# A change to a kernel

A Trainium2 kernel in Tile. Each change is traced through the code before it is run; then its result is given, and at the end why.

## The reference

~~~python
import numpy as np
import jax
import jax.numpy as jnp
def _softmax(x, axis=-1):
    return jax.nn.softmax(x, axis=axis)
def _gelu(x):
    return jax.nn.gelu(x, approximate=True)
def _silu(x):
    return jax.nn.silu(x)
def _sigmoid(x):
    return jax.nn.sigmoid(x)
def _layernorm(x, axis=-1, eps=1e-5):
    m = jnp.mean(x, axis=axis, keepdims=True)
    v = jnp.var(x, axis=axis, keepdims=True)
    return (x - m) / jnp.sqrt(v + eps)
def _scatter_add(tgt, idx, src, axis=0):
    return tgt.at[idx].add(src)
def _segment_sum(src, seg, n):
    return jax.ops.segment_sum(src, seg, n)
kernel_name = 'mk_adj_preln_d2_adj_512_f6270d'
def setup_inputs(seed: int = 0):
    np.random.seed(seed)
    _w = jnp.asarray
    def _rec_inputs():
        import jax
        import jax.numpy as jnp
        _gk = jax.random.key(seed)
        x = -0.0002928 + 1 * jax.random.normal(jax.random.fold_in(_gk, 1), (4096, 512), jnp.float32)
        _a = jax.random.bernoulli(jax.random.fold_in(_gk, 2), 0.00390625, (4096, 4096))
        _a = jnp.logical_or(_a, jnp.swapaxes(_a, -1, -2))
        _a = jnp.logical_or(_a, jnp.eye(4096, dtype=bool))
        _af = _a.astype(jnp.float32)
        _af = _af * jax.random.uniform(jax.random.fold_in(_gk, 3), (4096, 4096), jnp.float32, 0.05, 1)
        adj = _af
        return x, adj
    x, adj = _rec_inputs()
    def _L0_gnn_setup():
        import jax, jax.numpy as jnp
        import numpy as np
        N = 8192
        DIN = 512
        DOUT = 512
        key = jax.random.key(seed)
        k1, k2, k3 = jax.random.split(key, 3)
        x = jax.random.normal(k1, (N, DIN), dtype=jnp.float32)
        adj = jax.random.uniform(k2, (N, N), dtype=jnp.float32)
        W = jax.random.normal(k3, (DIN, DOUT), dtype=jnp.float32) * (1.0 / np.sqrt(DIN))
        b = jnp.zeros((DOUT,), dtype=jnp.float32)
        return {'x': x, 'adj': adj, 'W': W, 'b': b}
    _L0_gnn_all = _L0_gnn_setup()
    _L0_gnn_in = {k: v for k, v in _L0_gnn_all.items() if k in ('W', 'b', )}
    del _L0_gnn_all
    def _L1_gnn_setup():
        import jax, jax.numpy as jnp
        import numpy as np
        ALPHA = 0.2
        NEG_INF = -1000000000000.0
        key = jax.random.key(seed)
        k1, k2, k3, k4, k5 = jax.random.split(key, 5)
        N, F = (4096, 512)
        inp = jax.random.normal(k1, (N, F), dtype=jnp.float32)
        adj = jax.random.randint(k2, (N, N), 0, 2).astype(jnp.float32)
        W = jax.random.normal(k3, (F, F), dtype=jnp.float32) * (1.414 / np.sqrt(F))
        a = jax.random.normal(k4, (2 * F, 1), dtype=jnp.float32) * 0.05
        wtrans = jax.random.normal(k5, (2 * F, F), dtype=jnp.float32) * (1.414 / np.sqrt(1.5 * F))
        return {'inp': inp, 'adj': adj, 'W': W, 'a': a, 'wtrans': wtrans}
    _L1_gnn_all = _L1_gnn_setup()
    _L1_gnn_in = {k: v for k, v in _L1_gnn_all.items() if k in ('W', 'a', 'wtrans', )}
    del _L1_gnn_all
    return {
        "x": x,
        "adj": adj,
        "L0_gnn_W": _L0_gnn_in["W"],
        "L0_gnn_b": _L0_gnn_in["b"],
        "L1_gnn_W": _L1_gnn_in["W"],
        "L1_gnn_a": _L1_gnn_in["a"],
        "L1_gnn_wtrans": _L1_gnn_in["wtrans"],
    }
def reference(x, adj, L0_gnn_W, L0_gnn_b, L1_gnn_W, L1_gnn_a, L1_gnn_wtrans):
    import jax
    import jax.numpy as jnp
    def _L0_gnn_ref(x, adj, W, b):
        import jax, jax.numpy as jnp
        import numpy as np
        N = 8192
        DIN = 512
        DOUT = 512
        rowsum = adj.sum(axis=1)
        d_inv_sqrt = jnp.where(rowsum > 0, rowsum ** (-0.5), 0.0)
        normalized_adj = d_inv_sqrt[:, None] * adj * d_inv_sqrt[None, :]
        support = normalized_adj @ x
        out = support @ W + b
        return jax.nn.relu(out)
    def _L1_gnn_ref(inp, adj, W, a, wtrans):
        import jax, jax.numpy as jnp
        import numpy as np
        ALPHA = 0.2
        NEG_INF = -1000000000000.0
        F_out = W.shape[1]
        h = inp @ W
        Wh1 = h @ a[:F_out, :]
        Wh2 = h @ a[F_out:, :]
        e = jax.nn.leaky_relu(Wh1 + Wh2.T, ALPHA)
        mask = adj > 0
        attention = jax.nn.softmax(jnp.where(mask, e, NEG_INF), axis=1)
        negative_attention = -jax.nn.softmax(jnp.where(mask, -e, NEG_INF), axis=1)
        h_prime = attention @ inp
        h_prime_negative = negative_attention @ inp
        h_prime_double = jnp.concatenate([h_prime, h_prime_negative], axis=1)
        new_h_prime = h_prime_double @ wtrans
        return jax.nn.elu(new_h_prime)
    h = jnp.maximum(_layernorm(x, axis=-1), 0.0)
    x = x + _L0_gnn_ref(h, adj, L0_gnn_W, L0_gnn_b)
    h = jnp.maximum(_layernorm(x, axis=-1), 0.0)
    x = x + _L1_gnn_ref(h, adj, L1_gnn_W, L1_gnn_a, L1_gnn_wtrans)
    return x
~~~

## The kernel

This version passes the check below. Lines that stand in the diff are not repeated here, as marked.

~~~python
from contextlib import ExitStack
import concourse.bass as bass
import concourse.tile as tile
from concourse import bass_isa, mybir
from concourse._compat import with_exitstack
# ... lines 6 to 11 stand in the diff
PSUM = bass.MemoryType.PSUM
DRAM = bass.MemoryType.DRAM
P = 128
IB = 512
# ... lines 16 to 241 stand in the diff
        def make_rows(b):
            def tile_of(pool, tag):
                return pool.tile([P, IB], F32, tag=tag, name=f"{tag}_{b}")
            s_ps = bank(f"s_ps{b}")
            for it in range(NT):
                k = b * NT + it
                s_bc = small.tile([P, P], F32, tag="s_bc", name=f"s_bc{k}")
                nc.vector.tensor_scalar(s_bc, ones, s_all[:, k : k + 1], None, ALU.mult)
                nc.tensor.transpose(s_ps[:, it * P : (it + 1) * P], s_bc, ident)
            s = tile_of(tmp, "s")
            nc.scalar.copy(s, s_ps)
            top = [tile_of(tmp, f"top{g}") for g in range(2)]
            for g in range(2):
                nc.gpsimd.partition_all_reduce(
                    top[g], run_max[b][g], P, bass_isa.ReduceOp.max
                )
            a1, b1, a2, b2 = (tile_of(rows, n) for n in ("a1", "b1", "a2", "b2"))
            slope = a1
            nc.vector.tensor_scalar(
                slope, top[0], 0.5 * NEG, 1.0 - ALPHA, ALU.is_lt, ALU.mult
            )
            z = top[0]
            nc.vector.tensor_tensor(z, top[0], s, ALU.add)
            nc.vector.scalar_tensor_tensor(slope, slope, ALPHA, z, ALU.add, ALU.mult)
            nc.vector.tensor_tensor(z, z, slope, ALU.max)
            nc.vector.tensor_tensor(a1, s, z, ALU.subtract)
            nc.vector.scalar_tensor_tensor(b1, s, ALPHA, z, ALU.mult, ALU.subtract)
            z = top[1]
            nc.vector.tensor_tensor(z, s, top[1], ALU.subtract)
            nc.vector.scalar_tensor_tensor(z, z, ALPHA, z, ALU.mult, ALU.max)
            nc.vector.tensor_tensor(a2, z, s, ALU.subtract)
            nc.vector.scalar_tensor_tensor(b2, s, -ALPHA, z, ALU.mult, ALU.add)
            row[b] = ((a1, b1), (a2, b2))
        def weights_tile(b, g, j):
            a_row, b_row = row[b][g]
            p = p_pool.tile([P, IB], F32, tag="p", name=f"p{b}_{g}_{j}")
            bias = (t_all, nt_all)[g]
            nc.scalar.activation(p, a_row, AF.Identity, bias=bias[:, j : j + 1])
            nc.vector.scalar_tensor_tensor(
                p,
                b_row,
                t02_all[:, j : j + 1],
                p,
                (ALU.add, ALU.subtract)[g],
                (ALU.max, ALU.min)[g],
            )
            nc.vector.scalar_tensor_tensor(
                p, nm[b, j // 2][:, j % 2, :], NEG, p, ALU.mult, ALU.add
            )
            nc.scalar.activation(p, p, AF.Exp)
            return p
        def inverse_sums(b, g, total):
            cs = bank(f"cs{b}_{g}")
            for it in range(NT):
                nc.tensor.matmul(
                    cs[:, it : it + 1],
                    total[:, it * P : (it + 1) * P],
                    ones[:, 0:1],
                    start=True,
                    stop=True,
                )
            rl = small.tile([P, NT], F32, tag=f"rl{g}", name=f"rl{b}_{g}")
            nc.vector.reciprocal(rl, cs[:, 0:NT])
            if g:
                nc.vector.tensor_scalar(rl, rl, -1.0, None, ALU.mult)
            return rl
        def finish1(b, u, rl0, total1):
            rl = (rl0, inverse_sums(b, 1, total1))
            for it in range(NT):
                j = b * NT + it
                x1 = work.tile([P, F], F32, tag="x1", name=f"x1_{j}")
                nc.gpsimd.dma_start(out=x1, in_=x1_dram[j])
                pg = [bank(f"o1_{j}_{g}") for g in range(2)]
                for g in range(2):
                    for c in range(FC):
                        nc.tensor.matmul(
                            pg[g],
                            u[g][:, c, it * P : (it + 1) * P],
                            wt_sb[:, g * FC + c, :],
                            start=c == 0,
                            stop=c == FC - 1,
                        )
                y = work.tile([P, F], F32, tag="y", name=f"y1_{j}")
                nc.vector.tensor_scalar(y, pg[0], rl[0][:, it : it + 1], None, ALU.mult)
                nc.vector.scalar_tensor_tensor(
                    y, pg[1], rl[1][:, it : it + 1], y, ALU.mult, ALU.add
                )
                e = work.tile([P, F], F32, tag="e", name=f"e{j}")
                nc.vector.tensor_scalar(e, y, 0.0, None, ALU.min)
                nc.scalar.activation(e, e, AF.Exp)
# ... lines 332 to 337 stand in the diff
            u, total, rl0 = {}, {}, None
            for g in range(2):
                acc = [bank(f"u{b}_{g}_{c}") for c in range(FC)]
                total[g] = small.tile([P, IB], F32, tag=f"tot{g}", name=f"tot{b}_{g}", bufs=1)
                for j in range(NJ):
                    step = g * NJ + j
                    if b + 1 < NB:
                        if step % 3 == 0 and step // 3 < NP:
                            max_unit(b + 1, step // 3)
                        if step == 3 * NP + 2:
                            make_rows(b + 1)
                    if g == 0 and j == 3 and pending is not None:
                        finish1(*pending)
                    if g == 1 and j == 4:
                        rl0 = inverse_sums(b, 0, total[0])
                    p = weights_tile(b, g, j)
                    for c in range(FC):
                        nc.tensor.matmul(
                            acc[c],
                            inp[j][:, c * P : (c + 1) * P],
                            p,
                            start=j == 0,
                            stop=j == NJ - 1,
                        )
                    if j == 0:
                        nc.gpsimd.tensor_copy(total[g], p)
                    else:
                        nc.gpsimd.tensor_tensor(total[g], total[g], p, ALU.add)
                u[g] = u_pool.tile([P, FC, IB], F32, tag=f"u{g}", name=f"u_sb{b}_{g}")
                for c in range(FC):
                    if c % 2:
                        nc.vector.tensor_copy(u[g][:, c, :], acc[c])
                    else:
# ... lines 371 to 376 stand in the diff
    from concourse.bass_utils import run_bass_kernel_spmd
    n, f = x.shape
    arrays = {
        "in_x": x,
        "in_adj": adj,
        "in_adj_t": adj.T,
        "in_w0": L0_gnn_W,
        "in_b0": L0_gnn_b.reshape(1, f),
        "in_w1_t": L1_gnn_W.T,
        "in_a": L1_gnn_a.reshape(-1, P).T,
        "in_wtrans": L1_gnn_wtrans,
    }
    arrays = {k: np.ascontiguousarray(v) for k, v in arrays.items()}
    nc = bacc.Bacc("TRN2", target_bir_lowering=False, num_devices=1)
    args = [
        nc.dram_tensor(k, v.shape, mybir.dt.from_np(v.dtype), kind="ExternalInput").ap()
        for k, v in arrays.items()
    ]
    args.append(nc.dram_tensor("out", (n, f), F32, kind="ExternalOutput").ap())
    with tile.TileContext(nc) as tc:
        gcn_gat_kernel(tc, *args)
    r = run_bass_kernel_spmd(nc, [arrays], core_ids=[0])
    return r.results[0]["out"]
~~~

## The check

Each version is built for the chip and then run in the instruction-level simulator with its race detector on. The run must end, and the outputs must be finite and agree with the reference within bounds. A version can fail by a data race, a semaphore race, a deadlock, NaN or inf, wrong values, a read of memory that it has not written, or a refusal by the build. The simulator fills memory that was never written with NaN and refuses most reads of bytes that still belong to an earlier tile. Tile gives a tile its slot at its first write; tiles of one tag take their slots in the order in which the code first writes them, while other ready work may be reordered; a deadlock over slots is found when the kernel is built.

## Change 1, to the kernel above

~~~diff
--- before.py
+++ after.py
@@ -6,6 +6,9 @@
 from concourse.masks import make_identity
 F32 = mybir.dt.float32
 U8 = mybir.dt.uint8
+U16 = mybir.dt.uint16
+I32 = mybir.dt.int32
+BF16 = mybir.dt.bfloat16
 AF = mybir.ActivationFunctionType
 ALU = mybir.AluOpType
 AX = mybir.AxisListType
@@ -16,226 +19,69 @@
 EPS = 1e-5
 ALPHA = 0.2
 NEG = -1e12
+RB = 64
+WB = 16
+NQ = 4
+CAP = 480
+ROW_T = 512
+ROW_W = 528
+ROW = 560
+MAXS = 40.0
 TINY = 2.0**-110
-@with_exitstack
-def gcn_gat_kernel(
-    ctx: ExitStack,
-    tc: tile.TileContext,
-    x: bass.AP,
-    adj: bass.AP,
-    adj_t: bass.AP,
-    w0: bass.AP,
-    b0: bass.AP,
-    w1_t: bass.AP,
-    a_cols: bass.AP,
-    wtrans: bass.AP,
-    out: bass.AP,
+def dense_layer1(
+    tc, adj_t, wtrans, out, x1_dram, table, s_all, t_all, ident, ones, load_adj_t, bank
 ):
     nc = tc.nc
-    N, F = x.shape
-    NJ = N // P
+    N, F = out.shape
+    NJ, NB, NT, FC = N // P, N // IB, IB // P, F // P
     NP = NJ // 2
-    NB = N // IB
-    NT = IB // P
-    FC = F // P
-    RC = N // 4
-    const = ctx.enter_context(tc.tile_pool(name="const", bufs=1))
-    inp_pool = ctx.enter_context(tc.tile_pool(name="inp", bufs=1))
-    nm_even = ctx.enter_context(tc.tile_pool(name="nm_even", bufs=1))
-    ain = ctx.enter_context(tc.tile_pool(name="ain", bufs=4))
-    mrow = ctx.enter_context(tc.tile_pool(name="mrow", bufs=1))
-    qpool = ctx.enter_context(tc.tile_pool(name="q", bufs=2))
-    ps = ctx.enter_context(tc.tile_pool(name="ps", bufs=8, space=PSUM))
-    dram = ctx.enter_context(tc.tile_pool(name="dram", bufs=1, space=DRAM))
-    def bank(name):
-        return ps.tile([P, 512], F32, tag="ps", name=name)
-    ident = const.tile([P, P], F32, name="ident")
-    make_identity(nc, ident)
-    ones = const.tile([P, P], F32, name="ones")
-    nc.gpsimd.memset(ones, 1.0)
-    d_all = const.tile([P, NJ], F32, name="d_all")
-    s_all = const.tile([P, NJ], F32, name="s_all")
-    t_all = const.tile([P, NJ], F32, name="t_all")
-    nt_all = const.tile([P, NJ], F32, name="nt_all")
-    t02_all = const.tile([P, NJ], F32, name="t02_all")
-    inp = [inp_pool.tile([P, F], F32, tag=f"inp{j}", name=f"inp{j}") for j in range(NJ)]
-    x1_dram = [dram.tile([P, F], F32, tag=f"x1d{j}", name=f"x1d{j}") for j in range(NJ)]
+    QJ, QR = NJ // NQ, N // NQ + 1
     nm = {}
     run_max = {}
-    def load_adj_t(b, jp):
-        at = ain.tile([P, 2, IB], F32, tag="ain", name=f"at{b}_{jp}")
-        nc.sync.dma_start(
-            out=at,
-            in_=adj_t[jp * 2 * P : (jp + 1) * 2 * P, b * IB : (b + 1) * IB].rearrange(
-                "(c p) i -> p c i", p=P
-            ),
-        )
-        return at
-    def make_mask(pool, b, jp, at):
-        m = pool.tile([P, 2, IB], U8, tag=f"nm{jp}", name=f"nm{b}_{jp}")
-        nc.vector.tensor_scalar(m, at, 0.0, None, ALU.is_le)
-        nm[b, jp] = m
-    def fold_max(b, j):
-        m = nm[b, j // 2][:, j % 2, :]
-        if j == 0:
-            run_max[b] = [
-                mrow.tile([P, IB], F32, tag=f"run{g}", name=f"run{g}_{b}") for g in range(2)
-            ]
-        for g, bias in enumerate((t_all, nt_all)):
-            r = run_max[b][g]
-            q = r if j == 0 else qpool.tile([P, IB], F32, tag="q", name=f"q{b}_{j}_{g}")
-            nc.scalar.activation(q, m, AF.Identity, bias=bias[:, j : j + 1], scale=NEG)
-            if j:
-                nc.vector.tensor_tensor(r, r, q, ALU.max)
-    def rstd_of(pool, mv, extra, name):
-        v = pool.tile([P, 2], F32, tag="rv", name=f"rv{name}")
-        nc.vector.tensor_scalar(v[:, 0:1], mv[:, 1:2], EPS, None, ALU.add)
-        n = 1
-        if extra is not None:
-            nc.vector.tensor_scalar(v[:, 1:2], extra, TINY, None, ALU.max)
-            n = 2
-        r = pool.tile([P, 2], F32, tag="rr", name=f"rr{name}")
-        nc.vector.reciprocal(r[:, :n], v[:, :n])
-        nc.scalar.activation(r[:, :n], r[:, :n], AF.Sqrt)
-        return r
-    def mean_var(pool, xt, name):
-        st = pool.tile([P, 6], F32, tag="st", name=f"st{name}")
-        nc.vector.bn_stats(st, xt)
-        mv = pool.tile([P, 2], F32, tag="mv", name=f"mv{name}")
-        nc.vector.bn_aggr(mv, st)
-        return mv
-    with tc.tile_pool(name="hd", bufs=1) as hd_pool, tc.tile_pool(
-        name="w0", bufs=1
-    ) as w0_pool, tc.tile_pool(name="sup", bufs=1) as sup_pool, tc.tile_pool(
-        name="work0", bufs=2
-    ) as work, tc.tile_pool(name="small0", bufs=4) as small:
-        w0_sb = w0_pool.tile([P, FC, F], F32, name="w0_sb")
-        b_bc = w0_pool.tile([P, F], F32, name="b_bc")
-        wa_bc = [w0_pool.tile([P, F], F32, tag=f"wa{g}", name=f"wa{g}") for g in range(2)]
-        hd = {}
-        def load_weights():
-            nc.scalar.dma_start(out=w0_sb, in_=w0.rearrange("(c p) f -> p c f", p=P))
-            b_row = small.tile([1, F], F32, tag="b_row", name="b_row", bufs=1)
-            nc.scalar.dma_start(out=b_row, in_=b0)
-            nc.gpsimd.partition_broadcast(b_bc, b_row)
-            a_sb = small.tile([P, 2 * FC], F32, tag="a_sb", name="a_sb", bufs=1)
-            nc.scalar.dma_start(out=a_sb, in_=a_cols)
-            acc = [bank(f"wa_ps{g}") for g in range(2)]
-            for c in range(FC):
-                wt_c = work.tile([P, F], F32, tag="xt", name=f"w1t{c}")
-                nc.scalar.dma_start(out=wt_c, in_=w1_t[c * P : (c + 1) * P, :])
-                for g in range(2):
-                    a_bc = small.tile([P, P], F32, tag="a_bc", name=f"a_bc{g}_{c}", bufs=2)
-                    k = g * FC + c
-                    nc.vector.tensor_scalar(a_bc, ones, a_sb[:, k : k + 1], None, ALU.mult)
-                    nc.tensor.matmul(acc[g], a_bc, wt_c, start=c == 0, stop=c == FC - 1)
-            for g in range(2):
-                nc.scalar.copy(wa_bc[g], acc[g])
-        def prepare(j):
-            xt = work.tile([P, F], F32, tag="xt", name=f"xt{j}")
-            nc.scalar.dma_start(out=xt, in_=x[j * P : (j + 1) * P, :])
-            part = small.tile([P, 4], F32, tag="part", name=f"part{j}")
-            for c in range(4):
-                ar = ain.tile([P, RC], F32, tag="ain", name=f"ar{j}_{c}")
-                nc.sync.dma_start(
-                    out=ar, in_=adj[j * P : (j + 1) * P, c * RC : (c + 1) * RC]
-                )
-                if c % 2:
-                    nc.scalar.activation(ar, ar, AF.Identity, accum_out=part[:, c : c + 1])
-                else:
-                    nc.vector.tensor_reduce(part[:, c : c + 1], ar, AX.X, ALU.add)
-            rs = small.tile([P, 1], F32, tag="rs", name=f"rs{j}")
-            nc.vector.tensor_reduce(rs, part, AX.X, ALU.add)
-            mv = mean_var(small, xt, f"a{j}")
-            r = rstd_of(small, mv, rs, f"a{j}")
-            pos = small.tile([P, 1], F32, tag="pos", name=f"pos{j}")
-            nc.vector.tensor_scalar(pos, rs, 0.0, None, ALU.is_gt)
-            d = d_all[:, j : j + 1]
-            nc.vector.tensor_tensor(d, r[:, 1:2], pos, ALU.mult)
-            h = hd_pool.tile([P, F], F32, tag=f"hd{j}", name=f"hd{j}")
-            nc.vector.tensor_scalar(h, xt, mv[:, 0:1], r[:, 0:1], ALU.subtract, ALU.mult)
-            nc.vector.tensor_scalar(h, h, 0.0, d, ALU.max, ALU.mult)
-            hd[j] = h
-        def finish0(b, sup):
-            for it in range(NT):
-                j = b * NT + it
-                po = bank(f"o0_{j}")
-                for c in range(FC):
-                    nc.tensor.matmul(
-                        po,
-                        sup[:, c, it * P : (it + 1) * P],
-                        w0_sb[:, c, :],
-                        start=c == 0,
-                        stop=c == FC - 1,
-                    )
-                xt = work.tile([P, F], F32, tag="xt", name=f"xr{j}")
-                nc.gpsimd.dma_start(out=xt, in_=x[j * P : (j + 1) * P, :])
-                y = work.tile([P, F], F32, tag="y", name=f"y0_{j}")
-                nc.vector.scalar_tensor_tensor(
-                    y, po, d_all[:, j : j + 1], b_bc, ALU.mult, ALU.add
-                )
-                nc.vector.scalar_tensor_tensor(y, y, 0.0, xt, ALU.max, ALU.add)
-                nc.gpsimd.dma_start(out=x1_dram[j], in_=y)
-                mv = mean_var(small, y, f"b{j}")
-                r = rstd_of(small, mv, None, f"b{j}")
-                nc.vector.tensor_scalar(
-                    inp[j], y, mv[:, 0:1], r[:, 0:1], ALU.subtract, ALU.mult
-                )
-                nc.scalar.activation(inp[j], inp[j], AF.Relu)
-                for g, vec in enumerate((s_all, t_all)):
-                    prod = qpool.tile([P, F], F32, tag="q", name=f"prod{j}_{g}")
-                    nc.vector.tensor_tensor(prod, inp[j], wa_bc[g], ALU.mult)
-                    nc.vector.tensor_reduce(vec[:, j : j + 1], prod, AX.X, ALU.add)
-                tj = t_all[:, j : j + 1]
-                nc.vector.tensor_scalar(nt_all[:, j : j + 1], tj, -1.0, None, ALU.mult)
-                nc.vector.tensor_scalar(t02_all[:, j : j + 1], tj, ALPHA, None, ALU.mult)
-                fold_max(0, j)
-        pending = None
-        for b in range(NB):
-            acc = [bank(f"sup{b}_{c}") for c in range(FC)]
-            for jp in range(NP):
-                if b == 0:
-                    prepare(2 * jp)
-                    prepare(2 * jp + 1)
-                at = load_adj_t(b, jp)
-                if b == 0:
-                    make_mask(nm_even, b, jp, at)
-                for jj in range(2):
-                    j = 2 * jp + jj
-                    for c in range(FC):
-                        nc.tensor.matmul(
-                            acc[c],
-                            hd[j][:, c * P : (c + 1) * P],
-                            at[:, jj, :],
-                            start=j == 0,
-                            stop=j == NJ - 1,
-                        )
-                if b == 0 and jp == 1:
-                    load_weights()
-                if jp == 1 and pending is not None:
-                    finish0(*pending)
-            sup = sup_pool.tile([P, FC, IB], F32, tag="sup", name=f"sup_sb{b}")
-            for c in range(FC):
-                if c % 2:
-                    nc.vector.tensor_copy(sup[:, c, :], acc[c])
-                else:
-                    nc.scalar.copy(sup[:, c, :], acc[c])
-            pending = (b, sup)
-        finish0(*pending)
-    with tc.tile_pool(name="nm_odd", bufs=1) as nm_odd, tc.tile_pool(
-        name="wt", bufs=1
-    ) as wt_pool, tc.tile_pool(name="rows", bufs=2) as rows, tc.tile_pool(
-        name="tmp", bufs=1
-    ) as tmp, tc.tile_pool(name="p", bufs=6) as p_pool, tc.tile_pool(
-        name="u", bufs=1
-    ) as u_pool, tc.tile_pool(name="work1", bufs=2) as work, tc.tile_pool(
-        name="small1", bufs=2
-    ) as small:
+    with tc.tile_pool(name="inp", bufs=1) as inp_pool, tc.tile_pool(
+        name="nm_even", bufs=1
+    ) as nm_even, tc.tile_pool(name="nm_odd", bufs=1) as nm_odd, tc.tile_pool(
+        name="ain1", bufs=2
+    ) as ain, tc.tile_pool(name="mrow", bufs=1) as mrow, tc.tile_pool(
+        name="q", bufs=2
+    ) as qpool, tc.tile_pool(name="wt", bufs=1) as wt_pool, tc.tile_pool(
+        name="rows", bufs=1
+    ) as rows, tc.tile_pool(name="tmp", bufs=1) as tmp, tc.tile_pool(
+        name="p", bufs=3
+    ) as p_pool, tc.tile_pool(name="u", bufs=1) as u_pool, tc.tile_pool(
+        name="work1", bufs=1
+    ) as work, tc.tile_pool(name="small1", bufs=2) as small:
+        nt_all = small.tile([P, NJ], F32, tag="nt_all", name="nt_all", bufs=1)
+        nc.vector.tensor_scalar(nt_all, t_all, -1.0, None, ALU.mult)
+        t02_all = small.tile([P, NJ], F32, tag="t02_all", name="t02_all", bufs=1)
+        nc.vector.tensor_scalar(t02_all, t_all, ALPHA, None, ALU.mult)
+        inp = []
+        for j in range(NJ):
+            h = inp_pool.tile([P, F], F32, tag=f"inp{j}", name=f"inp{j}")
+            row = j // QJ * QR + j % QJ * P
+            nc.gpsimd.dma_start(out=h, in_=table[row : row + P, :F])
+            inp.append(h)
+        def make_mask(pool, b, jp, at):
+            m = pool.tile([P, 2, IB], U8, tag=f"nm{jp}", name=f"nm{b}_{jp}")
+            nc.vector.tensor_scalar(m, at, 0.0, None, ALU.is_le)
+            nm[b, jp] = m
+        def fold_max(b, j):
+            m = nm[b, j // 2][:, j % 2, :]
+            if j == 0:
+                run_max[b] = [
+                    mrow.tile([P, IB], F32, tag=f"run{g}", name=f"run{g}_{b}") for g in range(2)
+                ]
+            for g, bias in enumerate((t_all, nt_all)):
+                r = run_max[b][g]
+                q = r if j == 0 else qpool.tile([P, IB], F32, tag="q", name=f"q{b}_{j}_{g}")
+                nc.scalar.activation(q, m, AF.Identity, bias=bias[:, j : j + 1], scale=NEG)
+                if j:
+                    nc.vector.tensor_tensor(r, r, q, ALU.max)
         wt_sb = wt_pool.tile([P, 2 * FC, F], F32, name="wt_sb")
         nc.scalar.dma_start(out=wt_sb, in_=wtrans.rearrange("(c p) f -> p c f", p=P))
         row = {}
         def max_unit(b, jp):
-            at = load_adj_t(b, jp)
+            at = load_adj_t(ain, b, jp)
             make_mask(nm_odd if b % 2 else nm_even, b, jp, at)
             for jj in range(2):
                 fold_max(b, 2 * jp + jj)
@@ -332,6 +178,8 @@
                 nc.vector.scalar_tensor_tensor(y, y, 0.0, x1, ALU.max, ALU.add)
                 nc.vector.scalar_tensor_tensor(e, e, -1.0, y, ALU.add, ALU.add)
                 nc.gpsimd.dma_start(out=out[j * P : (j + 1) * P, :], in_=e)
+        for jp in range(NP):
+            max_unit(0, jp)
         make_rows(0)
         pending = None
         for b in range(NB):
@@ -371,6 +219,466 @@
                         nc.scalar.copy(u[g][:, c, :], acc[c])
             pending = (b, u, rl0, total[1])
         finish1(*pending)
+@with_exitstack
+def gcn_gat_kernel(
+    ctx: ExitStack,
+    tc: tile.TileContext,
+    x: bass.AP,
+    adj: bass.AP,
+    adj_t: bass.AP,
+    w0: bass.AP,
+    b0: bass.AP,
+    w1_t: bass.AP,
+    a_cols: bass.AP,
+    wtrans: bass.AP,
+    out: bass.AP,
+):
+    nc = tc.nc
+    N, F = x.shape
+    NJ = N // P
+    NP = NJ // 2
+    NB = N // IB
+    NT = IB // P
+    FC = F // P
+    RC = N // 4
+    NR = N // RB
+    NH = NR // 2
+    QN = N // NQ
+    QJ = NJ // NQ
+    QR = QN + 1
+    NK = NQ * CAP // P
+    WPR = RB // WB
+    RPT = NR // NQ
+    const = ctx.enter_context(tc.tile_pool(name="const", bufs=1))
+    ps = ctx.enter_context(tc.tile_pool(name="ps", bufs=8, space=PSUM))
+    dram = ctx.enter_context(tc.tile_pool(name="dram", bufs=1, space=DRAM))
+    def bank(name):
+        return ps.tile([P, 512], F32, tag="ps", name=name)
+    ident = const.tile([P, P], F32, name="ident")
+    make_identity(nc, ident)
+    ident16 = const.tile([P, P], BF16, name="ident16")
+    nc.vector.tensor_copy(ident16, ident)
+    ones = const.tile([P, P], F32, name="ones")
+    nc.gpsimd.memset(ones, 1.0)
+    d_all = const.tile([P, NJ], F32, name="d_all")
+    s_all = const.tile([P, NJ], F32, name="s_all")
+    t_all = const.tile([P, NJ], F32, name="t_all")
+    s_bc = const.tile([P, N], F32, name="s_bc")
+    wts = const.tile([P, WB], U16, name="wts")
+    for k in range(WB):
+        nc.gpsimd.memset(wts[:, k : k + 1], 1 << k)
+    base = const.tile([P, 1], F32, name="base")
+    for q in range(NQ):
+        nc.gpsimd.memset(base[q * NH : (q + 1) * NH, :], float(q * QR + QN))
+    sign = const.tile([P, 1], F32, name="sign")
+    nc.gpsimd.memset(sign[:RB, :], 1.0)
+    nc.gpsimd.memset(sign[RB:, :], -1.0)
+    keys1 = const.tile([P, QN], F32, name="keys1")
+    count = const.tile([P, 2], F32, name="count")
+    lst1 = const.tile([P, CAP], F32, name="lst1")
+    idx = [const.tile([P, NH, NK], I32, name=f"idx{g}") for g in range(2)]
+    x1_dram = [dram.tile([P, F], F32, tag=f"x1d{j}", name=f"x1d{j}") for j in range(NJ)]
+    table = [dram.tile([NQ * QR, ROW], F32, tag=f"table{g}", name=f"table{g}") for g in range(NQ)]
+    lst_dram = [dram.tile([NH, NQ, CAP], I32, tag=f"ld{g}", name=f"ld{g}") for g in range(2)]
+    def rows_of(g, q):
+        return table[g][q * QR : q * QR + QN, :].rearrange("(k p) c -> p k c", p=P)
+    def load_adj_t(pool, b, jp):
+        at = pool.tile([P, 2, IB], F32, tag="ain", name=f"at{b}_{jp}")
+        nc.sync.dma_start(
+            out=at,
+            in_=adj_t[jp * 2 * P : (jp + 1) * 2 * P, b * IB : (b + 1) * IB].rearrange(
+                "(c p) i -> p c i", p=P
+            ),
+        )
+        return at
+    def list_round(keys, lst, r):
+        top = lst[:, 8 * r : 8 * r + 8]
+        nc.vector.max(top, keys)
+        if r + 1 < CAP // 8:
+            nc.vector.match_replace(keys, top, keys, 0.0)
+    def finish_list(g, lst):
+        li = const.tile([P, CAP], I32, tag="li", name=f"li{g}", bufs=1)
+        nc.vector.tensor_scalar(li, lst, -1.0, base, ALU.mult, ALU.add)
+        for q in range(NQ):
+            nc.sync.dma_start(out=lst_dram[g][:, q, :], in_=li[q * NH : (q + 1) * NH, :])
+        nc.sync.dma_start(
+            out=idx[g], in_=lst_dram[g].rearrange("b q n -> b (q n)").rearrange("b (p k) -> p b k", k=NK)
+        )
+    def mean_var(pool, xt, name):
+        st = pool.tile([P, 6], F32, tag="st", name=f"st{name}")
+        nc.vector.bn_stats(st, xt)
+        mv = pool.tile([P, 2], F32, tag="mv", name=f"mv{name}")
+        nc.vector.bn_aggr(mv, st)
+        return mv
+    def rstd_of(pool, mv, extra, name):
+        v = pool.tile([P, 2], F32, tag="rv", name=f"rv{name}")
+        nc.vector.tensor_scalar(v[:, 0:1], mv[:, 1:2], EPS, None, ALU.add)
+        n = 1
+        if extra is not None:
+            nc.vector.tensor_scalar(v[:, 1:2], extra, TINY, None, ALU.max)
+            n = 2
+        r = pool.tile([P, 2], F32, tag="rr", name=f"rr{name}")
+        nc.vector.reciprocal(r[:, :n], v[:, :n])
+        nc.scalar.activation(r[:, :n], r[:, :n], AF.Sqrt)
+        return r
+    with tc.tile_pool(name="hd", bufs=1) as hd_pool, tc.tile_pool(
+        name="w0", bufs=1
+    ) as w0_pool, tc.tile_pool(name="ain", bufs=5) as ain, tc.tile_pool(
+        name="sup", bufs=1
+    ) as sup_pool, tc.tile_pool(name="bits", bufs=2) as bits_pool, tc.tile_pool(
+        name="work0", bufs=2
+    ) as work, tc.tile_pool(name="small0", bufs=4) as small, tc.tile_pool(
+        name="list", bufs=1
+    ) as list_pool:
+        rank = list_pool.tile([P, QN], F32, name="rank")
+        nc.gpsimd.iota(
+            rank, [[-1, QN]], base=QN, channel_multiplier=0, allow_small_or_imprecise_dtypes=True
+        )
+        flags = [list_pool.tile([P, QJ, NQ, NH], F32, name=f"flags{g}") for g in range(2)]
+        keys = [list_pool.tile([P, QN], F32, name="keys0"), keys1]
+        lst = [list_pool.tile([P, CAP], F32, name="lst0"), lst1]
+        w0_sb = w0_pool.tile([P, FC, F], F32, name="w0_sb")
+        b_bc = w0_pool.tile([P, F], F32, name="b_bc")
+        wa_bc = [w0_pool.tile([P, F], F32, tag=f"wa{g}", name=f"wa{g}") for g in range(2)]
+        zero = w0_pool.tile([NQ, ROW], F32, name="zero")
+        nc.gpsimd.memset(zero, 0.0)
+        for g in range(NQ):
+            nc.gpsimd.dma_start(
+                out=table[g].rearrange("(q r) c -> q r c", r=QR)[:, QN, :], in_=zero
+            )
+        hd = {}
+        words = {}
+        def make_keys(g):
+            kp = ps.tile([P, QN], BF16, tag="ps", name=f"kp{g}")
+            bits = list_pool.tile([P, QJ, NQ, NH], BF16, tag="flag16", name=f"flag16_{g}")
+            nc.vector.tensor_scalar(bits, flags[g], 0.0, None, ALU.is_gt)
+            for k in range(QJ):
+                nc.tensor.transpose(
+                    kp[:, k * P : (k + 1) * P], bits[:, k].rearrange("p q b -> p (q b)"), ident16
+                )
+            nc.vector.tensor_reduce(count[:, g : g + 1], kp, AX.X, ALU.add)
+            nc.vector.tensor_tensor(keys[g], kp, rank, ALU.mult)
+        def load_weights():
+            nc.scalar.dma_start(out=w0_sb, in_=w0.rearrange("(c p) f -> p c f", p=P))
+            b_row = small.tile([1, F], F32, tag="b_row", name="b_row", bufs=1)
+            nc.scalar.dma_start(out=b_row, in_=b0)
+            nc.gpsimd.partition_broadcast(b_bc, b_row)
+            a_sb = small.tile([P, 2 * FC], F32, tag="a_sb", name="a_sb", bufs=1)
+            nc.scalar.dma_start(out=a_sb, in_=a_cols)
+            acc = [bank(f"wa_ps{g}") for g in range(2)]
+            for c in range(FC):
+                wt_c = work.tile([P, F], F32, tag="xt", name=f"w1t{c}")
+                nc.scalar.dma_start(out=wt_c, in_=w1_t[c * P : (c + 1) * P, :])
+                for g in range(2):
+                    a_bc = small.tile([P, P], F32, tag="a_bc", name=f"a_bc{g}_{c}", bufs=2)
+                    k = g * FC + c
+                    nc.vector.tensor_scalar(a_bc, ones, a_sb[:, k : k + 1], None, ALU.mult)
+                    nc.tensor.matmul(acc[g], a_bc, wt_c, start=c == 0, stop=c == FC - 1)
+            for g in range(2):
+                nc.scalar.copy(wa_bc[g], acc[g])
+        def prepare(j):
+            xt = work.tile([P, F], F32, tag="xt", name=f"xt{j}")
+            nc.scalar.dma_start(out=xt, in_=x[j * P : (j + 1) * P, :])
+            part = small.tile([P, 4], F32, tag="part", name=f"part{j}")
+            for c in range(4):
+                ar = ain.tile([P, RC], F32, tag="ain", name=f"ar{j}_{c}")
+                nc.sync.dma_start(
+                    out=ar, in_=adj[j * P : (j + 1) * P, c * RC : (c + 1) * RC]
+                )
+                if c != 1:
+                    nc.scalar.activation(ar, ar, AF.Identity, accum_out=part[:, c : c + 1])
+                else:
+                    nc.vector.tensor_reduce(part[:, c : c + 1], ar, AX.X, ALU.add)
+            rs = small.tile([P, 1], F32, tag="rs", name=f"rs{j}")
+            nc.vector.tensor_reduce(rs, part, AX.X, ALU.add)
+            mv = mean_var(small, xt, f"a{j}")
+            r = rstd_of(small, mv, rs, f"a{j}")
+            pos = small.tile([P, 1], F32, tag="pos", name=f"pos{j}")
+            nc.vector.tensor_scalar(pos, rs, 0.0, None, ALU.is_gt)
+            d = d_all[:, j : j + 1]
+            nc.vector.tensor_tensor(d, r[:, 1:2], pos, ALU.mult)
+            h = hd_pool.tile([P, F], F32, tag=f"hd{j}", name=f"hd{j}")
+            nc.vector.tensor_scalar(h, xt, mv[:, 0:1], r[:, 0:1], ALU.subtract, ALU.mult)
+            nc.vector.tensor_scalar(h, h, 0.0, d, ALU.max, ALU.mult)
+            hd[j] = h
+        def pack(b, jp, at):
+            g, n = b // 2, IB // WB
+            if g not in words:
+                words[g] = bits_pool.tile([P, NJ, RPT * WPR], U16, tag="words", name=f"words{g}")
+            m = bits_pool.tile([P, 2 * n, WB], U16, tag="m", name=f"m{b}_{jp}")
+            nc.vector.scalar_tensor_tensor(
+                m,
+                at.rearrange("p c (w k) -> p (c w) k", k=WB),
+                0.0,
+                wts[:, :].unsqueeze(1).to_broadcast([P, 2 * n, WB]),
+                ALU.is_gt,
+                ALU.mult,
+            )
+            w = words[g][:, 2 * jp : 2 * jp + 2, (b % 2) * n : (b % 2 + 1) * n]
+            with nc.allow_low_precision("sums of different powers of two below 2**16 are exact"):
+                nc.vector.tensor_reduce(
+                    w, m.rearrange("p (c w) k -> p c w k", c=2), AX.X, ALU.add
+                )
+            q, k = 2 * jp // QJ, 2 * jp % QJ
+            half, r = b // (NB // 2), (b % (NB // 2)) * (IB // RB)
+            nc.vector.tensor_reduce(
+                flags[half][:, k : k + 2, q, r : r + IB // RB],
+                w.rearrange("p c (b w) -> p c b w", w=WPR),
+                AX.X,
+                ALU.max,
+            )
+            if b % 2 and k + 2 == QJ:
+                nc.gpsimd.dma_start(
+                    out=rows_of(g, q)[:, :, ROW_W : ROW_W + RPT * WPR // 2],
+                    in_=words[g][:, q * QJ : (q + 1) * QJ, :].bitcast(F32),
+                )
+        def finish0(b, sup):
+            for it in range(NT):
+                j = b * NT + it
+                po = bank(f"o0_{j}")
+                for c in range(FC):
+                    nc.tensor.matmul(
+                        po,
+                        sup[:, c, it * P : (it + 1) * P],
+                        w0_sb[:, c, :],
+                        start=c == 0,
+                        stop=c == FC - 1,
+                    )
+                xt = work.tile([P, F], F32, tag="xt", name=f"xr{j}")
+                nc.gpsimd.dma_start(out=xt, in_=x[j * P : (j + 1) * P, :])
+                y = work.tile([P, F], F32, tag="y", name=f"y0_{j}")
+                nc.vector.scalar_tensor_tensor(
+                    y, po, d_all[:, j : j + 1], b_bc, ALU.mult, ALU.add
+                )
+                nc.vector.scalar_tensor_tensor(y, y, 0.0, xt, ALU.max, ALU.add)
+                nc.gpsimd.dma_start(out=x1_dram[j], in_=y)
+                mv = mean_var(small, y, f"b{j}")
+                r = rstd_of(small, mv, None, f"b{j}")
+                h = work.tile([P, ROW_T + 1], F32, tag="h", name=f"h{j}")
+                nc.vector.tensor_scalar(
+                    h[:, :F], y, mv[:, 0:1], r[:, 0:1], ALU.subtract, ALU.mult
+                )
+                nc.scalar.activation(h[:, :F], h[:, :F], AF.Relu)
+                for g, vec in enumerate((s_all[:, j : j + 1], h[:, ROW_T : ROW_T + 1])):
+                    prod = work.tile([P, F], F32, tag="q", name=f"prod{j}_{g}")
+                    nc.vector.tensor_tensor(prod, h[:, :F], wa_bc[g], ALU.mult)
+                    nc.vector.tensor_reduce(vec, prod, AX.X, ALU.add)
+                nc.vector.tensor_copy(t_all[:, j : j + 1], h[:, ROW_T : ROW_T + 1])
+                q, k = j // QJ, j % QJ
+                for g in range(NQ):
+                    (nc.scalar, nc.gpsimd)[g % 2].dma_start(
+                        out=rows_of(g, q)[:, k, : ROW_T + 1], in_=h
+                    )
+            s_ps = bank(f"s_ps{b}")
+            for it in range(NT):
+                k = b * NT + it
+                sb = small.tile([P, P], F32, tag="sb", name=f"sb{k}", bufs=2)
+                nc.vector.tensor_scalar(sb, ones, s_all[:, k : k + 1], None, ALU.mult)
+                nc.tensor.transpose(s_ps[:, it * P : (it + 1) * P], sb, ident)
+            nc.scalar.copy(s_bc[:, b * IB : (b + 1) * IB], s_ps)
+        pending = None
+        rounds = CAP // 8
+        done = 0
+        for b in range(NB):
+            acc = [bank(f"sup{b}_{c}") for c in range(FC)]
+            for jp in range(NP):
+                if b == 0:
+                    prepare(2 * jp)
+                    prepare(2 * jp + 1)
+                at = load_adj_t(ain, b, jp)
+                for jj in range(2):
+                    j = 2 * jp + jj
+                    for c in range(FC):
+                        nc.tensor.matmul(
+                            acc[c],
+                            hd[j][:, c * P : (c + 1) * P],
+                            at[:, jj, :],
+                            start=j == 0,
+                            stop=j == NJ - 1,
+                        )
+                pack(b, jp, at)
+                if b == 0 and jp == 1:
+                    load_weights()
+                if jp == 1 and pending is not None:
+                    finish0(*pending)
+                if b == NB // 2 and jp == 2:
+                    make_keys(0)
+                if b > NB // 2 or (b == NB // 2 and jp > 2):
+                    for _ in range(2):
+                        if done < rounds:
+                            list_round(keys[0], lst[0], done)
+                            done += 1
+                            if done == rounds:
+                                finish_list(0, lst[0])
+            sup = sup_pool.tile([P, FC, IB], F32, tag="sup", name=f"sup_sb{b}")
+            for c in range(FC):
+                if c % 2:
+                    nc.vector.tensor_copy(sup[:, c, :], acc[c])
+                else:
+                    nc.scalar.copy(sup[:, c, :], acc[c])
+            pending = (b, sup)
+        make_keys(1)
+        finish0(*pending)
+        ok = small.tile([P, 5], F32, tag="ok", name="ok", bufs=1)
+        nc.vector.tensor_reduce(ok[:, 0:1], count, AX.X, ALU.max)
+        nc.vector.tensor_scalar(ok[:, 0:1], ok[:, 0:1], float(CAP), None, ALU.is_le)
+        nc.vector.tensor_reduce(ok[:, 1:2], d_all, AX.X, ALU.min)
+        nc.vector.tensor_scalar(ok[:, 1:2], ok[:, 1:2], 0.0, None, ALU.is_gt)
+        for g, vec in enumerate((s_all, t_all)):
+            sq = small.tile([P, NJ], F32, tag="sq", name=f"sq{g}", bufs=1)
+            nc.vector.tensor_tensor(sq, vec, vec, ALU.mult)
+            nc.vector.tensor_reduce(ok[:, 2 + g : 3 + g], sq, AX.X, ALU.max)
+            nc.vector.tensor_scalar(
+                ok[:, 2 + g : 3 + g], ok[:, 2 + g : 3 + g], MAXS * MAXS, None, ALU.is_le
+            )
+        nc.vector.tensor_reduce(ok[:, 4:5], ok[:, 0:4], AX.X, ALU.min)
+        ok_ps = bank("ok_ps")
+        nc.tensor.matmul(ok_ps[0:1, 0:1], ok[:, 4:5], ones[:, 0:1], start=True, stop=True)
+        verdict = const.tile([1, 1], I32, name="verdict")
+        nc.vector.tensor_copy(verdict, ok_ps[0:1, 0:1])
+    def sparse_layer1():
+        with tc.tile_pool(name="wt", bufs=1) as wt_pool, tc.tile_pool(
+            name="g", bufs=3
+        ) as g_pool, tc.tile_pool(name="p", bufs=2) as p_pool, tc.tile_pool(
+            name="tmp", bufs=2
+        ) as tmp, tc.tile_pool(name="ut", bufs=2) as ut_pool, tc.tile_pool(
+            name="work1", bufs=2
+        ) as work, tc.tile_pool(name="small1", bufs=2) as small:
+            wt_sb = wt_pool.tile([P, 2 * FC, F], F32, name="wt_sb")
+            nc.scalar.dma_start(out=wt_sb, in_=wtrans.rearrange("(c p) f -> p c f", p=P))
+            gath, wgt, us, uts = {}, {}, {}, {}
+            def gather(r):
+                gt = g_pool.tile([P, NK, ROW], F32, tag="g", name=f"g{r}")
+                for k in range(NK):
+                    nc.gpsimd.indirect_dma_start(
+                        out=gt[:, k, :],
+                        out_offset=None,
+                        in_=table[r // RPT],
+                        in_offset=bass.IndirectOffsetOnAxis(
+                            ap=idx[r // NH][:, r % NH, k : k + 1], axis=0
+                        ),
+                    )
+                gath[r] = gt
+            def weights(r):
+                gt = gath[r]
+                z = tmp.tile([P, NK, RB], F32, tag="z", name=f"z{r}")
+                nc.vector.tensor_tensor(
+                    z,
+                    gt[:, :, ROW_T : ROW_T + 1].to_broadcast([P, NK, RB]),
+                    s_bc[:, r * RB : (r + 1) * RB].unsqueeze(1).to_broadcast([P, NK, RB]),
+                    ALU.add,
+                )
+                nc.vector.scalar_tensor_tensor(z, z, ALPHA, z, ALU.mult, ALU.max)
+                m = tmp.tile([P, NK * WPR, WB], U16, tag="m1", name=f"m1_{r}")
+                w = gt[:, :, ROW_W:].bitcast(U16)[:, :, (r % RPT) * WPR : (r % RPT + 1) * WPR]
+                nc.vector.tensor_tensor(
+                    m.rearrange("p (k w) c -> p k w c", k=NK),
+                    w.unsqueeze(3).to_broadcast([P, NK, WPR, WB]),
+                    wts[:, :].unsqueeze(1).unsqueeze(1).to_broadcast([P, NK, WPR, WB]),
+                    ALU.bitwise_and,
+                )
+                p = p_pool.tile([P, NK, 2, RB], F32, tag="p", name=f"p{r}")
+                for g in range(2):
+                    e = tmp.tile([P, NK, RB], F32, tag="e", name=f"e{r}_{g}")
+                    nc.scalar.activation(e, z, AF.Exp, scale=(1.0, -1.0)[g])
+                    nc.vector.scalar_tensor_tensor(
+                        p[:, :, g, :],
+                        m.rearrange("p (k w) c -> p k (w c)", k=NK),
+                        0.0,
+                        e,
+                        ALU.is_gt,
+                        ALU.mult,
+                    )
+                total = small.tile([P, 2 * RB], F32, tag="total", name=f"total{r}")
+                nc.vector.tensor_reduce(total, p.rearrange("p k g c -> p (g c) k"), AX.X, ALU.add)
+                wgt[r] = (p, total)
+            def product(r):
+                p, total = wgt.pop(r)
+                gt = gath.pop(r)
+                u = bank(f"u{r}")
+                for k in range(NK):
+                    nc.tensor.matmul(
+                        u,
+                        p[:, k].rearrange("p g c -> p (g c)"),
+                        gt[:, k, :F],
+                        start=k == 0,
+                        stop=k == NK - 1,
+                    )
+                cs = bank(f"cs{r}")
+                nc.tensor.matmul(cs[:, 0:1], total, ones[:, 0:1], start=True, stop=True)
+                rl = small.tile([P, 1], F32, tag="rl", name=f"rl{r}")
+                nc.vector.reciprocal(rl, cs[:, 0:1])
+                nc.vector.tensor_tensor(rl, rl, sign, ALU.mult)
+                us[r] = work.tile([P, F], F32, tag="us", name=f"us{r}")
+                nc.scalar.activation(us[r], u, AF.Copy, scale=rl)
+            def turn(r):
+                if r % 2 == 0:
+                    uts[r // 2] = ut_pool.tile([P, 2, FC, P], F32, tag="ut", name=f"ut{r // 2}")
+                tp = ps.tile([P, FC, 2, RB], F32, tag="ps", name=f"tp{r}")
+                u = us.pop(r)
+                for c in range(FC):
+                    nc.tensor.transpose(
+                        tp[:, c].rearrange("p g i -> p (g i)"), u[:, c * P : (c + 1) * P], ident
+                    )
+                for g in range(2):
+                    nc.scalar.copy(
+                        uts[r // 2][:, g, :, (r % 2) * RB : (r % 2 + 1) * RB], tp[:, :, g, :]
+                    )
+            def finish1(j):
+                ut = uts.pop(j)
+                x1 = work.tile([P, F], F32, tag="x1", name=f"x1_{j}")
+                nc.sync.dma_start(out=x1, in_=x1_dram[j])
+                po = bank(f"o1_{j}")
+                for g in range(2):
+                    for c in range(FC):
+                        nc.tensor.matmul(
+                            po,
+                            ut[:, g, c, :],
+                            wt_sb[:, g * FC + c, :],
+                            start=g == 0 and c == 0,
+                            stop=g == 1 and c == FC - 1,
+                        )
+                e = work.tile([P, F], F32, tag="eo", name=f"eo{j}")
+                nc.vector.tensor_scalar(e, po, 0.0, None, ALU.min)
+                nc.scalar.activation(e, e, AF.Exp)
+                y = work.tile([P, F], F32, tag="y", name=f"y1_{j}")
+                nc.vector.scalar_tensor_tensor(y, po, 0.0, x1, ALU.max, ALU.add)
+                nc.vector.scalar_tensor_tensor(e, e, -1.0, y, ALU.add, ALU.add)
+                nc.sync.dma_start(out=out[j * P : (j + 1) * P, :], in_=e)
+            done = 0
+            gather(0)
+            gather(1)
+            weights(0)
+            for r in range(NR):
+                if r + 2 < NR:
+                    gather(r + 2)
+                if r + 1 < NR:
+                    weights(r + 1)
+                for _ in range(3):
+                    if done < CAP // 8:
+                        list_round(keys1, lst1, done)
+                        done += 1
+                        if done == CAP // 8:
+                            finish_list(1, lst1)
+                product(r)
+                if r:
+                    turn(r - 1)
+                    if r % 2 == 0:
+                        finish1(r // 2 - 1)
+            turn(NR - 1)
+            finish1(NJ - 1)
+    go = nc.values_load(
+        verdict[0:1, 0:1],
+        min_val=0,
+        max_val=P,
+        skip_runtime_bounds_check_because="a sum of 128 zeros and ones",
+    )
+    with tc.If(go == P) as branch:
+        sparse_layer1()
+    with branch.Else():
+        dense_layer1(
+            tc, adj_t, wtrans, out, x1_dram, table[0], s_all, t_all, ident, ones, load_adj_t, bank
+        )
 def kernel(x, adj, L0_gnn_W, L0_gnn_b, L1_gnn_W, L1_gnn_a, L1_gnn_wtrans):
     import numpy as np
     import concourse.bacc as bacc
~~~

### Trace

1. The hunks in order.
   - Constants: dtypes, RB=64, WB=16, NQ=4, CAP=480, ROW_T=512, ROW_W=528, ROW=560.
   - The old second phase becomes `dense_layer1`, with its own pools (`rows` bufs=1, `p` bufs=3, `ain1` bufs=2, `work1` bufs=1). `inp` is reloaded from `table[0]`, and `max_unit(0, jp)` is added.
   - The new main body has `pack`, `make_keys`, `list_round`, `finish_list`, and `finish0` writing four DRAM tables.
   - A verdict feeds `tc.If(go == P)`, which chooses `sparse_layer1` or the dense path.

2. Dimensions: N=4096, F=512, NJ=32, NP=16, NB=8, NR=64, NH=32, QN=1024, QJ=8, QR=1025, NK=1920/128=15, WPR=4, RPT=16.

3. `pack`, at b=0, jp=0: `at` [P,2,512] is viewed as [P,64,16]. `is_gt` times `wts` gives 0 or 2^k, and the sum over 16 is at most 65535, so U16 holds it. The reduce stands under `allow_low_precision`.
   - Words take columns (b%2)*32 on, out of 64.
   - Flags take r=(b%4)*8 to +8, so b=3 ends at 32=NH.
   - At b=7, jp=15: q=3, k=6, so `k + 2 == QJ` and words[3] of quarter 3 is stored. Every quarter of every table gets its 32 floats at 528..559. Both ends match.

4. `make_keys(0)` is issued at b=4, jp=2, after `flags[0]` was filled by b=0..3. Transposing `bits[:, k]` puts partition q*32+b and column k*128+p into `kp`. That is 1024 bf16, or 2048 bytes: one bank. The output dtype equals the input's, as a transpose needs by the Trainium skill's PSUM page. Each run is 128 elements, even and word-aligned, so paired writes land in place. Readers have one PSUM input each.

5. Lists: `rank` runs 1024..1, so a key of 1024-c gives q*1025+1024-(1024-c) = q*1025+c. A zero key gives q*1025+1024, the row written by the `zero` DMA. Positive keys in a row are distinct, so `match_replace` cannot remove two. List 0 takes 2 rounds at each of 13 steps of b=4, then 32 per b, reaching 60 during b=6. List 1 takes 3 per r, reaching 60 at r=19. `gather(32)` is issued at r=30, after `finish_list(1, ...)`. The writers precede the readers.

6. `idx` layout: [32,4,480] flattened is [32,1920], which is (128 p, 15 k). Any permutation serves, because `gt[:, k, :]`, the weights and the matmul contraction use the same p and k.

7. Does the gather read unwritten DRAM? `finish0` writes columns 0..512 and `pack` writes 528..559, so columns 513..527 of ordinary rows are never written, while `in_=table[r // RPT]` copies whole rows of 560. Those bytes reach `gt` as NaN. The compute reads are `gt[:, k, :F]`, `ROW_T : ROW_T + 1` and `gt[:, :, ROW_W:]`, none of which touches 513..527. NaN therefore cannot reach a value. Whether copying the gap alone is refused depends on the simulator's treatment of a DMA; the printed code does not settle it. This remains a risk.

8. Sparse mathematics: `z` is t_j+s_i through leaky ReLU. `m` tests bit c of word (r%16)*4+w, which is row r*64+w*16+c. `p` holds both exponentials masked, and padding has words 0 and so weight 0. The MAXS bound keeps exponents at 80 or less, and exp(80) is about 5.5e34, finite in fp32. `u` has partition (g,i); `rl` times `sign` normalises and negates the second half. `tp[:, :, g, :]` returns to `ut[:, g, c, i]`, and `finish1` contracts with `wt_sb[:, g*FC+c]`. That is the reference formula, with ELU as max + exp(min) - 1 + x1.

9. Operand shapes: the bitwise AND has free dims k, w, c, three per operand beyond the partition, and all U16. The Trainium skill's three 3-D patterns fit. All SBUF input pairs begin at partition 0, so no quadrant mismatch arises. Memsets start at multiples of 32.

10. Slots in the sparse loop: g has 3, and gather(r+2) replaces r-1, whose product precedes it. p and `total` have 2, and weights(r+1) replaces r-1. `ut` has 2, and finish1(r//2-1) frees one before the next. Banks: `u`, `cs`, `tp`, `po` come and go among 8. In phase 0, four `acc` banks leave four for `po`, `s_ps`, `kp` and `wa_ps`. No cycle.

11. Dense slots: is `rows` with bufs=1 a deadlock? make_rows(b+1) stands at step 50, while a2 and b2 of block b are read to step 63. The first write of the new a2 must wait, but steps 50..63 need the old a2, b2, `nm` and p and nothing from make_rows(b+1), so later ready work can proceed and free them. The held `s` and `top` tiles are not needed by those steps. a1 and b1 were last read at step 31. No cycle, provided ready work passes the held write.

12. Space in bytes per partition. const is about 29,984.
   - Phase 0: +65,536+16,576+20,480+8,192+12,288+16,448+5,184+20,352 = 195,040.
   - Sparse: +16,384+100,800+15,360+19,200+8,192+16,384+1,088 = 207,392.
   - Dense: +65,536 (inp) +32,768 (masks) +8,192 (ain1) +4,096 (mrow) +4,096 (q) +16,384 (wt) +8,192 (rows) +6,144 (tmp) +6,144 (p) +16,384 (u) +6,144 (work1) +5,504 (small1) = 209,568.
   - Usable is about 212,800, so all fit, the dense path with about 3,200 to spare.

13. Tags: `flags{g}` and `idx{g}` give a name and no tag. If both lists shared one slot, flags[1] could not be written before flags[0] is freed by make_keys(0), whereas pack at b=4, jp=0 writes flags[1] first. Tile could still run make_keys(0) earlier, but idx[0] and idx[1] are both live in turn. Elsewhere explicit names vary per instance while `tag` is added where sharing is meant, which suggests untagged tiles are distinct by name.

14. Verdict: a diagonal quarter expects about 64+378=442 columns with deviation 15, against 480. Either branch can be taken. The dense path reads `table[0]` rows j//8*1025+j%8*128, columns :F, all written by `finish0`. `t_all` is complete before both branches.

15. Weighing: no certain fault was found. The riskiest access is the gather over columns 513..527; it is closed for values by `gt[:, k, :F]` and `gt[:, :, ROW_W:]`. Remaining risks are the builder's treatment of names and the large branches. The forecast is that the version passes.

Verdict before the run: it passes the check (chance of passing: 66 in 100).

### Result

The version produced NaN or inf.

~~~text
NonfiniteError: table0_138 has 1695 nan elements, 2.3646763392857144% of the runs that the gather moves
~~~

## Trying a fix

Step 7 found this gap. `table0_138` is likely the DRAM tile `table0`. One gather moves 128 rows of ROW = 560, or 71680 elements, and 1695 is 2.3646763...% of them: 113 ordinary rows times the 15 unwritten columns 513..527. The remaining 15 indices point at the written zero row.

~~~diff
--- before.py
+++ after.py
@@ -455,5 +455,6 @@
                 mv = mean_var(small, y, f"b{j}")
                 r = rstd_of(small, mv, None, f"b{j}")
-                h = work.tile([P, ROW_T + 1], F32, tag="h", name=f"h{j}")
+                h = work.tile([P, ROW_W], F32, tag="h", name=f"h{j}")
+                nc.gpsimd.memset(h[:, ROW_T + 1 :], 0.0)
                 nc.vector.tensor_scalar(
                     h[:, :F], y, mv[:, 0:1], r[:, 0:1], ALU.subtract, ALU.mult
@@ -468,5 +469,5 @@
                 for g in range(NQ):
                     (nc.scalar, nc.gpsimd)[g % 2].dma_start(
-                        out=rows_of(g, q)[:, k, : ROW_T + 1], in_=h
+                        out=rows_of(g, q)[:, k, :ROW_W], in_=h
                     )
             s_ps = bank(f"s_ps{b}")
~~~

Each ordinary row now gets columns 0..527 from `h` and 528..559 from `words`, in all four tables; the zero row was already whole. The two stores stay disjoint. Two `h` slots grow by 60 bytes each before padding, against a phase 0 total near 195,040. The 15-column memset touches no column that a later write to `h` needs. The larger risk is a fault in the sparse phase, which the first gather had hidden. Chance of passing: 80 in 100.

The patched version passed the check.

The run bears out the gap: with columns 513..527 written, the version passes, and no second fault lay behind the first gather. The patch removes the unwritten read at its source and keeps all of the change, at the price of one small memset for each 128-row tile `j` and a wider store. It changes no value that the kernel computes, so it only quiets the check. Setting `ROW_W = 513` and `ROW = 545` would also close the gap, which no run tested. The patched version was not run on a chip.

## Why change 1 failed

The rule comes from the check and its message: the gather's source must be written and finite over all that it moves, whether or not a later instruction uses the columns. Before the change nothing gathered packed rows.

For a chip the code settles it: compute reads only `gt[:, k, :F]`, column `ROW_T` and `gt[:, :, ROW_W:]`, so the stray bytes reach no result.

The trace in hindsight. Step 7 found the bytes and their way into `gt`. It then showed that no arithmetic reads them, which holds, and left the copy itself as "a risk". Step 15 called the access "closed for values" and forecast a pass. That forecast rests on a DMA being free to carry unwritten bytes, which this check does not allow the gather.

The check printed before the run lists NaN or inf and a read of memory that the version has not written, and fills unwritten memory with NaN. The gather is such a read, and its source width, 560 against 513 plus 32 written columns, was already on the page. No unseen line was needed.

Step 14's "Either branch can be taken" is narrowed by the result: the only indirect gather stands in `sparse_layer1`, so that branch was entered.

To carry over. When a change packs fields into DRAM rows and gathers whole rows, add up the columns that each writer fills against the row width. Under this checker a gap fails at the gather, even if no later instruction uses it.
